# A change to a kernel

A Trainium2 kernel in raw Bass. Each change is traced through the code before it is run; then its result is given, and at the end why.

## The inputs

From the reference program:

~~~python
kernel_name = 'mk_gnn_resnorm_d4_gnn_r32_dc1c43'
~~~

The reference program's inputs, by name, type and shape:

~~~text
x: float32 [3125, 32]
src: int32 [53125]
dst: int32 [53125]
edge_attr_2: float32 [53125, 2]
L0_gnn_W_gat: float32 [32, 128]
L0_gnn_attn_l: float32 [4, 32]
L0_gnn_attn_r: float32 [4, 32]
L0_gnn_W_ih: float32 [96, 128]
L0_gnn_W_hh: float32 [96, 32]
L0_gnn_b_ih: float32 [96]
L0_gnn_b_hh: float32 [96]
L1_gnn_lambda_max: float32 [1]
L1_gnn_cheb_W: float32 [96, 32]
L1_gnn_cheb_b: float32 [32]
L1_gnn_src_W: float32 [32, 32]
L1_gnn_src_b: float32 [32]
L1_gnn_dst_W: float32 [32, 32]
L1_gnn_dst_b: float32 [32]
L1_gnn_attn: float32 [1, 32]
L2_gnn_weight: float32 [4, 4, 32, 32]
L3_gnn_beta: float32 [1]
~~~

## The kernel

This version passes the check below. Parts that the changes do not touch are left out, as marked.

~~~python
from contextlib import ExitStack
import concourse.bass as bass
from concourse import mybir
F32 = mybir.dt.float32
I32 = mybir.dt.int32
BF16 = mybir.dt.bfloat16
F16 = mybir.dt.float16
ALU = mybir.AluOpType
ACT = mybir.ActivationFunctionType
X_AXIS = mybir.AxisListType.X
BIG = 1.0e30
TINY = 1.0e-30
# ... lines 13 to 15 left out
class Count:
    def __init__(self, n=0):
        self.n = n
        self.reg = None
        self.per = 0
    def up(self, k=1):
        self.n += k
        return self.at()
    def at(self, ahead=0):
        if self.reg is None:
            return self.n + ahead
        return self.reg * self.per + (self.n + ahead)
    def enter(self, reg, per):
        self.reg, self.per, self.first = reg, per, self.n
    def leave(self, turns):
        assert self.n - self.first == self.per, (self.n - self.first, self.per)
        self.n = self.first + self.per * turns
        self.reg = None
def gnn_kernel(nc, x, src, dst, edge_attr, W_gat, attn_l, attn_r, W_ih, W_hh, b_ih, b_hh,
               lambda_max, cheb_W, cheb_b, src_W, src_b, dst_W, dst_b, attn, weight, beta, out):
    N, D = x.shape
    E = src.shape[0]
    H = attn_l.shape[0]
    P = 128
    NP = 125
    J = N // NP
    T = E // NP
    L = 25
    CH = T // L
    TURNS = (CH - 3) // 2
    HG = D + 1
    C0 = H * HG + H
    C1 = HG + 1
    W0 = D + 2 * H
    KV, KU = weight.shape[1], weight.shape[0]
    K2 = KU * KV
# ... lines 52 to 57 left out
    BANK = 512
    LS = 5
    SLOTS = L // LS
    ACT_HOT = [(c, t) for c in range(SLOTS) for t in range(LS) if t == 4 or (t == 3 and c % 2 == 0)]
    SLOT = 16
    with ExitStack() as ctx:
        def sb(name, shape, dt=F32):
            return ctx.enter_context(nc.sbuf_tensor(name, shape, dt))
        def sem(name):
            return ctx.enter_context(nc.semaphore(name))
        def dram(name, shape, dt=F32):
            return nc.dram_tensor(name, shape, dt, kind="Internal").ap()
        tab0_dram = dram("tab0_dram", (N, W0))
        tab_cheb_dram = [dram("tab_cheb0_dram", (N, D)), dram("tab_cheb1_dram", (N, D))]
        tab_fsrc_dram = dram("tab_fsrc_dram", (N, D))
        tab_fdst_dram = dram("tab_fdst_dram", (N, D))
        tab_y_dram = dram("tab_y_dram", (N, K2 * D))
        tab_x3_dram = dram("tab_x3_dram", (N, HG))
# ... lines 76 to 78 left out
        scan0_dram = dram("scan0_dram", (P * T, C0))
        scan1_dram = dram("scan1_dram", (P * T, C1))
        scanD_dram = dram("scanD_dram", (P * T, D))
        dst_i = sb("dst_i", [NP, T], I32)
        fence = sb("fence", [P, 2])
        same = sb("same", [NP, T])
        ident = sb("ident", [P, P])
        ones = sb("ones", [P, P])
# ... lines 87 to 94 left out
        node_f = sb("node_f", [NP, J])
        base_i = sb("base_i", [P, 1], I32)
        base_f = sb("base_f", [NP, 1])
        row_of = sb("row_of", [P, J], I32)
# ... lines 99 to 103 left out
        nodew = sb("nodew", [NP, 13, J])
        idx = sb("idx", [P, 2, L], I32)
        rows = sb("rows", [P, 2, L * W0])
        scan = sb("scan", [P, 2, L * C0])
        edges_d = sb("edges_d", [P, T * D])
        samec = sb("samec", [NP, 2, L])
        brk = sb("brk", [NP, L])
        mrun = sb("mrun", [NP, 2, H, L + 1])
        logit = sb("logit", [NP, H, L])
        rw = sb("rw", [NP, 2, 2, H, L])
        prod = sb("prod", [NP, L, D])
# ... lines 115 to 120 left out
        X = sb("X", [NP, J, D])
        agg = sb("agg", [P, J, C0])
        aggn = sb("aggn", [NP, J, P])
        bigT = sb("bigT", [P, J * NP])
# ... lines 125 to 155 left out
        ps = ctx.enter_context(nc.psum_tensor("ps", [P, 8, 512], F32))
# ... lines 157 to 161 left out
        starts_cleared = sem("starts_cleared")
        vec_done = sem("vec_done")
        vec_for_pe = sem("vec_for_pe")
        pe_for_vec = sem("pe_for_vec")
        group_in_psum = sem("group_in_psum")
        group_copied = sem("group_copied")
        vec_for_act = sem("vec_for_act")
        act_for_vec = sem("act_for_vec")
        vec_for_sync = sem("vec_for_sync")
# ... lines 171 to 177 stand in the diff
        local_in = sem("local_in")
        agg_in = sem("agg_in")
        idx_in = [sem("idx_in0"), sem("idx_in1")]
# ... lines 181 to 187 stand in the diff
        slot_used = sem("slot_used")
        sources_ready = sem("sources_ready")
        parts_ready = sem("parts_ready")
        onehot_ready = sem("onehot_ready")
        act_onehot_ready = sem("act_onehot_ready")
        half_hot_ready = sem("half_hot_ready")
        onehot_used = sem("onehot_used")
        out_stored = sem("out_stored")
        src_grid = src.rearrange("(p t) -> p t", t=T)
# ... lines 197 to 214 stand in the diff
                    c.enter(turn, per)
                step(2, 0, turn * (2 * L) + 2 * L)
                step(3, 1, turn * (2 * L) + 3 * L)
# ... lines 218 to 223 stand in the diff
            .rearrange("p (s t c) -> p s t c", s=SLOTS, t=LS)
        hots = [t.bitcast(BF16)[0:NP, i * N:(i + 1) * N]
                for t, i in [(scan[:, :, :].rearrange("p b c -> p (b c)"), 0),
                             (scan[:, :, :].rearrange("p b c -> p (b c)"), 1),
# ... lines 228 to 231 left out
        with nc.Block() as block:
            @block.sync
            def _(sp):
                vec_sync, scanned = Count(), Count()
                gathered = [Count(), Count()]
# ... lines 237 to 266 left out
                flat = starts32_dram.rearrange("(p t) c -> p (t c)", t=T)
                for a in range(0, T * D, 2 * L * C0):
                    sp.dma_start(flat[:, a:a + 2 * L * C0], whole).then_inc(starts_cleared, SLOT)
                def store_table(a, t):
                    sp.wait_ge(vec_for_sync, vec_sync.up())
                    sp.dma_start(nodes(a), t).then_inc(table_stored, SLOT)
                def load_edges(a, width, lots):
# ... lines 274 to 280 stand in the diff
                        if gathered[b].n or k >= 2:
                            sp.wait_ge(rows_in[b], gathered[b].at())
                        sp.dma_start(idx[0:NP, b, :], src_grid[:, bass.ds(t0, L)]).then_inc(idx_in[b], SLOT)
                        gathered[b].up(SLOT * L)
# ... lines 285 to 309 stand in the diff
                    sp.dma_start(tab_y_dram.rearrange("(p j) c -> p j c", j=J)[:, a:a + LS, :],
                                 products[:, a:a + LS, :]).then_inc(products_stored, SLOT)
                def load_indices(turn0, first):
                    for c in range(SLOTS):
                        if not first:
                            sp.wait_ge(slot_in[c], slot_n[c].up(SLOT * LS))
                        sp.dma_start(idx[0:NP, 0, c * LS:(c + 1) * LS], dst_grid[:, bass.ds(turn0 + c * LS, LS)])\
                            .then_inc(slot_idx_in[c], SLOT)
                slot_n = [Count() for c in range(SLOTS)]
                load_indices(0, True)
                with sp.Fori(0, CH - 1) as turn:
                    for c in slot_n:
                        c.enter(turn, SLOT * LS)
# ... lines 323 to 330 stand in the diff
                for b in range(2):
                    sp.wait_ge(scan_stored[b], len(ORDER) * SLOT * ((CH + 1 - b) // 2))
                sp.wait_ge(table_stored, 7 * SLOT)
                sp.wait_ge(scattered, (3 * J + len(ORDER)) * SLOT)
            @block.gpsimd
            def _(pool):
                vec_pool, used = Count(), Count()
                loaded = [Count(), Count()]
                put = Count()
                fences = Count()
                stored = [Count(), Count()]
# ... lines 342 to 363 left out
                def gather(o, table, index, s):
                    pool.indirect_dma_start(o, None, table, bass.IndirectOffsetOnAxis(index, 0)).then_inc(s, SLOT)
# ... lines 366 to 370 left out
                    for j in range(J):
                        scatter(a, start_i[:, j:j + 1], scat[:, j, 0:c], E - 1)
# ... lines 373 to 386 stand in the diff
                            .then_inc(fence_done, 1)
# ... lines 388 to 395 stand in the diff
                    pool.wait_ge(vec_for_pool, vec_pool.up())
                    scatter(scan_dram, mend_put_i[:, 0:1], mended[:, 0:C], E - 1)
                    pool.wait_ge(scattered, put.at())
                    for j in range(J):
# ... lines 400 to 406 stand in the diff
                pool.wait_ge(starts_cleared, SLOT * (1 + T * D // (2 * L * C0)))
                scatter_starts(starts4_dram, H)
                run_pass("gat")
# ... lines 410 to 415 left out
                gather(first_row[:, 0:D], tab_fdst_dram, first_i[:, 0:1], first_in)
                run_pass("gatv2")
# ... lines 418 to 447 stand in the diff
                gather(first_row[:, 0:D], tab_xn_dram, first_i[:, 0:1], first_in)
                run_pass("agnn")
            @block.tensor
            def _(pe):
                operand, group, copied = Count(), Count(), Count()
                def in_groups(product, groups=GROUPS):
                    for tiles in groups:
# ... lines 455 to 457 left out
                        for a, j in enumerate(tiles):
                            ins = product(ps[:, n % 2, :], a, j)
                        ins.then_inc(group_in_psum, 1)
# ... lines 461 to 463 left out
                def tile_T(t, j):
                    return t[:, j * NP:(j + 1) * NP]
# ... lines 466 to 472 stand in the diff
                    pe.wait_ge(vec_for_pe, operand.up())
                    for h in range(heads):
                        ins = pe.matmul(ps[0:NP, 6, h * NP:(h + 1) * NP], ones[0:NP, 0:NP], diag[:, h, :],
                                        start=True, stop=True)
                    ins.then_inc(pe_for_vec, 1)
                    pe.wait_ge(vec_for_pe, operand.up())
                    for h in range(heads):
                        ins = pe.transpose(ps[0:NP, 7, h * NP:(h + 1) * NP], cross[:, h * NP:(h + 1) * NP],
# ... lines 481 to 483 left out
                    for h in range(heads):
                        at = (L - 1) * C + h * HG
                        ins = pe.matmul(ps[0:NP, 6, h * HG:(h + 1) * HG], crossT[:, h, :],
                                        scan[0:NP, 0, at:at + HG], start=True, stop=True)
                    ins.then_inc(pe_for_vec, 1)
                def sum_into_sources():
                    hot, act_hot, part = Count(), Count(), Count()
                    def turn_of(begin, end):
                        for c in range(SLOTS):
                            pe.wait_ge(parts_ready, part.up())
                            for t in range(LS):
# ... lines 495 to 498 left out
                                for at in range(0, N, BANK):
                                    n = min(BANK, N - at)
                                    ins = pe.matmul(ps[0:3 * D, at // BANK, 0:n], parts[:, c, t, :],
# ... lines 502 to 530 left out
                for j in range(J):
                    ins = pe.matmul(ps[0:NP, 3, j * 2 * H:(j + 1) * 2 * H], tile_T(smallT, j)[0:D, :], w_lr[:, :],
# ... lines 533 to 574 left out
            def _(act):
                group, arg, value = Count(), Count(), Count()
                def copy_groups(place, source, func=ACT.Copy, groups=GROUPS):
                    for tiles in groups:
                        bank = ps[:, group.n % 2, :]
                        act.wait_ge(group_in_psum, group.up())
                        nc.scalar.activation(place(tiles), source(bank, len(tiles)), func)\
                            .then_inc(group_copied, 1)
# ... lines 583 to 613 stand in the diff
                            groups=[[j] for j in range(J)])
                sources, half, hot_used = Count(), Count(), Count(-L)
                def one_hots(first):
                    act.wait_ge(sources_ready, sources.up())
                    for c in range(SLOTS):
                        for t in range(LS):
# ... lines 620 to 628 left out
                            if not first or c:
                                act.wait_ge(onehot_used, hot_used.at(L - LS))
# ... lines 631 to 633 left out
                with act.Fori(0, CH - 1) as turn:
                    for c, per in ((sources, 1), (half, len(ACT_HOT)), (hot_used, L)):
                        c.enter(turn, per)
                    one_hots(False)
                copy_groups(lambda tiles: work2[:, tiles[0]:tiles[-1] + 1, :],
# ... lines 639 to 652 stand in the diff
                def per_node(slot):
                    return nodew[:, slot, :]
                def over(a, n):
                    return a.unsqueeze(len(a.shape)).broadcast_to(list(a.shape) + [n])
                def settle():
                    vec.wait_ge(vec_done, own.up())
                vec.memset(scan[:, :, :], 0.0).then_inc(scan_cleared, 1)
# ... lines 660 to 675 left out
                for i in range(2):
                    ins = vec.tensor_scalar(diag[:, i, :], ident[0:NP, 0:NP], ends[:, i:i + 1], None, ALU.mult)
# ... lines 678 to 685 left out
                for h in range(H):
                    ins = vec.tensor_copy(w_gatBD[h * D:(h + 1) * D, h * D:(h + 1) * D],
# ... lines 688 to 711 left out
                upto = edges_d[0:NP, 0:J * NP].rearrange("p (j q) -> p j q", j=J)
# ... lines 713 to 728 left out
                vec.tensor_copy(tab[0:NP, :, D:W0], lr).then_inc(vec_for_sync, 1)
                flat = work[:, :, :].rearrange("p j c -> p (j c)")[:, 0:T]
                vec.tensor_scalar(flat, dst_i[:, :], ends[:, 0:1], None, ALU.is_equal).then_inc(vec_done, 1)
                settle()
                vec.tensor_reduce(ends[:, 2:3], flat, X_AXIS, ALU.add).then_inc(vec_done, 1)
                settle()
                vec.scalar_tensor_tensor(ends[:, 3:4], ends[:, 2:3], -1.0, base_f[:, :], ALU.add, ALU.add)\
                    .then_inc(vec_done, 1)
# ... lines 737 to 748 stand in the diff
                vec.wait_ge(vec_for_pe, 4)
                vec.tensor_copy(nodew[:, PREV, 1:J], nodew[:, CUM, 0:J - 1])
                vec.wait_ge(pe_for_vec, pe_n.up())
                vec.tensor_copy(nodew[:, PREV, 0:1], ps[0:NP, 4, 2 * NP:2 * NP + 1]).then_inc(vec_done, 1)
                settle()
                vec.tensor_tensor(per_node(DEG), per_node(CUM), per_node(PREV), ALU.subtract).then_inc(vec_done, 1)
# ... lines 755 to 769 left out
                def fill_edges(width, at, filled=vec_done):
# ... lines 771 to 773 left out
                    vec.tensor_copy(ed[:, 0, :], first_row[0:NP, at:at + width]).then_inc(vec_done, 1)
                    settle()
                    for c in range(width):
                        ins = vec.tensor_tensor_scan(ed[:, :, c], same[:, :], ed[:, :, c], 0.0, ALU.mult, ALU.add)
# ... lines 778 to 804 stand in the diff
                        vec.tensor_copy(mrun[:, b, 0:heads, 0:1], mrun[:, 1 - b, 0:heads, L:L + 1])
                        for h in range(heads):
                            ins = vec.tensor_tensor_scan(mrun[:, b, h, 1:L + 1], brk[:, :], logit[:, h, :],
                                                         mrun[:, 1 - b, h, L:L + 1], ALU.add, ALU.max)
                        ins.then_inc(vec_done, 1)
                        settle()
                        m_now, m_before = mrun[:, b, 0:heads, 1:L + 1], mrun[:, b, 0:heads, 0:L]
                        vec.tensor_tensor(rw[:, b, 1, 0:heads, :], logit[:, 0:heads, :], m_now, ALU.subtract)
                        vec.tensor_tensor(rw[:, b, 0, 0:heads, :], m_before, m_now, ALU.subtract).then_inc(vec_done, 1)
                        settle()
# ... lines 815 to 833 stand in the diff
                    ins.then_inc(vec_for_pe, 1)
                    cr = cross[:, 0:heads * NP].rearrange("p (h q) -> p h q", h=heads)
# ... lines 836 to 864 left out
                    vec.tensor_tensor(mended[0:NP, 0:heads * HG], mended[0:NP, 0:heads * HG],
                                      ps[0:NP, 6, 0:heads * HG], ALU.add).then_inc(vec_for_pool, 1)
                    vec.wait_ge(agg_in, agg_n.up(J * SLOT))
                def finish_sums():
                    vec.wait_ge(pe_for_vec, pe_n.up())
                    vec.wait_ge(local_in, local_n.up(SLOT))
                    vec.tensor_tensor(mended[0:NP, 0:D], local[0:NP, 0:D], ps[0:NP, 6, 0:D], ALU.add)\
# ... lines 872 to 887 stand in the diff
                    rd = rden[:, :, 0:heads]
                    vec.tensor_scalar(rd, a[:, :, :, D], TINY, None, ALU.max).then_inc(vec_done, 1)
# ... lines 890 to 892 left out
                    vec.tensor_tensor(rd, rd, over(per_node(SOME), heads), ALU.mult).then_inc(vec_done, 1)
                    settle()
                    return a[:, :, :, 0:D], over(rd, D)
                def layer_norm(ready=vec_done):
# ... lines 897 to 905 left out
                    vec.tensor_reduce(per_node(RSTD), work[:, :, :], X_AXIS, ALU.add).then_inc(vec_done, 1)
                    settle()
                    vec.tensor_scalar(per_node(RSTD), per_node(RSTD), 1.0 / D, LN_EPS, ALU.mult, ALU.add)\
                        .then_inc(vec_for_act, 1)
                    vec.wait_ge(act_for_vec, act_n.up())
                    vec.reciprocal(per_node(RSTD), per_node(RSTD)).then_inc(vec_done, 1)
                    settle()
                    vec.tensor_tensor(X[:, :, :], X[:, :, :], over(per_node(RSTD), D), ALU.mult)\
# ... lines 914 to 920 stand in the diff
                def gat_logits(r, t0):
                    ed = edges_d[0:NP, bass.ds(t0 * H, L * H)].rearrange("p (t h) -> p h t", h=H)
                    vec.tensor_tensor(logit[:, :, :], r[:, :, D:D + H].rearrange("p t h -> p h t"), ed, ALU.add)\
# ... lines 924 to 946 left out
                vec.tensor_scalar(work2[:, :, :], work[:, :, :], 0.0, None, ALU.min).then_inc(vec_for_act, 1)
                vec.wait_ge(act_for_vec, act_n.up())
# ... lines 949 to 951 left out
                vec.scalar_tensor_tensor(X[:, :, :], work[:, :, :], -1.0, X[:, :, :], ALU.add, ALU.add)\
                    .then_inc(vec_done, 1)
# ... lines 954 to 960 stand in the diff
                vec.tensor_scalar(work2[:, :, :], X[:, :, :], scal[:, 4:5], None, ALU.mult).then_inc(vec_done, 1)
                settle()
                vec.scalar_tensor_tensor(aggn[:, :, D:2 * D], work[:, :, :], scal[:, 3:4], work2[:, :, :],
                                         ALU.mult, ALU.add).then_inc(vec_done, 1)
                settle()
# ... lines 966 to 971 stand in the diff
                settle()
                vec.scalar_tensor_tensor(aggn[:, :, 2 * D:3 * D], work[:, :, :], scal[:, 5:6], work2[:, :, :],
# ... lines 974 to 978 left out
                def gatv2_logits(r, t0):
# ... lines 980 to 988 left out
                    vec.tensor_reduce(logit[:, 0, :], prod[:, :, :], X_AXIS, ALU.add).then_inc(vec_done, 1)
# ... lines 990 to 994 left out
                vec.tensor_tensor(X[:, :, :], X[:, :, :], work[:, :, :], ALU.add).then_inc(vec_done, 1)
# ... lines 996 to 1002 stand in the diff
                    for i in range(KU):
                        centre, width = -1.0 + 2.0 * i / (KU - 1), 2.0 / (KU - 1)
                        ins = vec.tensor_scalar(tent[:, :, :, i],
                                                attr[:, bass.ds(t0, L), :].rearrange("p t c -> p c t"),
                                                centre, 1.0 / width, ALU.subtract, ALU.mult)
                    ins.then_inc(vec_done, 1)
# ... lines 1009 to 1029 left out
                    for c in range(SLOTS):
                        slot = slots[0:NP, c, :].rearrange("p (t k f) -> p t k f", k=K2, f=D)
                        msg = prod[:, c * LS:(c + 1) * LS, :]
                        vec.wait_ge(slot_in[c], slot_n[c].up(SLOT * LS))
# ... lines 1034 to 1052 stand in the diff
                                act_made.up()
                                continue
                            made.up()
                            if not first or c:
# ... lines 1057 to 1067 stand in the diff
                    spline_turn(turn * L + L, False)
                for c, per in per_turn:
                    c.leave(CH - 1)
                vec.wait_ge(onehot_used, T)
# ... lines 1072 to 1139 left out
def kernel(**inputs):
# ... lines 1141 to 1150 left out
    shape = inputs["x"].shape
# ... lines 1152 to 1155 left out
~~~

## The check

Each version is built for the chip and then run in the instruction-level simulator with its race detector on. The run must end, and the outputs must be finite and agree with the reference within bounds. A version can fail by a data race, a semaphore race, a deadlock, NaN or inf, wrong values, a read of memory that it has not written, or a refusal by the build. The simulator fills memory that was never written with NaN and refuses most reads of bytes that still belong to an earlier tile.

## Change 1, to the kernel above

~~~diff
--- before.py
+++ after.py
@@ -171,7 +171,7 @@
         vec_for_pool = sem("vec_for_pool")
         products_stored = sem("products_stored")
         table_stored = sem("table_stored")
-        dst_rows_in = sem("dst_rows_in")
+        dst_rows_in = [sem(f"dst_rows_in{i}") for i in range(4)]
         scattered = sem("scattered")
         first_in = sem("first_in")
         edges_in = sem("edges_in")
@@ -181,7 +181,9 @@
         rows_in = [sem("rows_in0"), sem("rows_in1")]
         fence_done = sem("fence_done")
         rows_used = sem("rows_used")
+        keep_ready = sem("keep_ready")
         chunk_scanned = sem("chunk_scanned")
+        rows_turned = sem("rows_turned")
         scan_stored = [sem("scan_stored0"), sem("scan_stored1")]
         slot_in = [sem(f"slot_in{c}") for c in range(SLOTS)]
         slot_idx_in = [sem(f"slot_idx_in{c}") for c in range(SLOTS)]
@@ -197,18 +199,12 @@
         dst_grid = dst.rearrange("(p t) -> p t", t=T)
         def nodes(a):
             return a.rearrange("(p j) c -> p (j c)", j=J)
-        PASSES = {
-            "gat": (tab0_dram, W0, scan0_dram, C0, H),
-            "cheb0": (tab_cheb_dram[0], D, scanD_dram, D, 0),
-            "cheb1": (tab_cheb_dram[1], D, scanD_dram, D, 0),
-            "gatv2": (tab_fsrc_dram, D, scan1_dram, C1, 1),
-            "agnn": (tab_x3_dram, HG, scan1_dram, C1, 1),
-        }
-        ORDER = list(PASSES)
-        def chunks(eng, counts, step):
+        def chunks(eng, counts, step, between=None):
             before = [c.n for c, per in counts]
             step(0, 0, 0)
             step(1, 1, L)
+            if between:
+                between()
             counts = [(c, c.n - n if per is None else per) for (c, per), n in zip(counts, before)]
             with eng.Fori(0, TURNS) as turn:
                 for c, per in counts:
@@ -218,6 +214,19 @@
             for c, per in counts:
                 c.leave(TURNS)
             step(CH - 1, 0, (CH - 1) * L)
+        PASSES = {
+            "gat": (tab0_dram, W0, scan0_dram, C0, H),
+            "cheb0": (tab_cheb_dram[0], D, scanD_dram, D, 0),
+            "cheb1": (tab_cheb_dram[1], D, scanD_dram, D, 0),
+            "gatv2": (tab_fsrc_dram, D, scan1_dram, C1, 1),
+            "agnn": (tab_x3_dram, HG, scan1_dram, C1, 1),
+        }
+        ORDER = list(PASSES)
+        def scan_views(name):
+            C = max(PASSES[name][4], 0) * HG or D
+            free = edges_d[0:NP, T * H:] if name == "gat" else bigT[0:NP, :]
+            z = [free[:, b * C * L:(b + 1) * C * L].rearrange("p (c t) -> p c t", t=L) for b in range(2)]
+            return z, free[:, 2 * C * L:3 * C * L].rearrange("p (c t) -> p c t", t=L), C
         products = edges_d[0:NP, 0:J * K2 * D].rearrange("p (j c) -> p j c", j=J)
         slots = edges_d[:, 0:SLOTS * LS * K2 * D].rearrange("p (s c) -> p s c", s=SLOTS)
         parts = agg[0:NP, :, :].rearrange("p j c -> p (j c)").bitcast(BF16)[:, 0:SLOTS * LS * 3 * D]\
@@ -274,7 +283,7 @@
                     sp.wait_ge(scattered, lots * SLOT)
                     sp.dma_start(edges_d[:, 0:T * width], a.rearrange("(p t) c -> p (t c)", t=T))\
                         .then_inc(edges_in, SLOT)
-                def run_pass(name):
+                def run_pass(name, between=None):
                     table, width, scan_dram, C, heads = PASSES[name]
                     grid = scan_dram.rearrange("(p t) c -> p (t c)", t=T)
                     def step(k, b, t0):
@@ -285,25 +294,24 @@
                         if k >= 2:
                             store(b, t0 - 2 * L)
                     def store(b, t0):
-                        sp.wait_ge(chunk_scanned, scanned.up())
+                        sp.wait_ge(rows_turned, scanned.up())
                         sp.dma_start(grid[:, bass.ds(t0 * C, L * C)], scan[:, b, 0:L * C])\
                             .then_inc(scan_stored[b], SLOT)
-                    chunks(sp, [(gathered[0], SLOT * L), (gathered[1], SLOT * L), (scanned, 2)], step)
+                    chunks(sp, [(gathered[0], SLOT * L), (gathered[1], SLOT * L), (scanned, 2)], step,
+                           between)
                     store(1, (CH - 2) * L)
                     store(0, (CH - 1) * L)
                 tabf = tab[:, :, :].rearrange("p j c -> p (j c)")
                 scatf = scat[:, :, :].rearrange("p j c -> p (j c)")
                 store_table(tab0_dram, tabf[0:NP, :])
-                load_edges(starts4_dram, H, J)
-                run_pass("gat")
+                run_pass("gat", lambda: load_edges(starts4_dram, H, J))
                 store_table(tab_cheb_dram[0], tabf[0:NP, 0:J * D])
                 run_pass("cheb0")
                 store_table(tab_cheb_dram[1], tabf[0:NP, 0:J * D])
                 run_pass("cheb1")
                 store_table(tab_fsrc_dram, tabf[0:NP, 0:J * D])
                 store_table(tab_fdst_dram, scatf[0:NP, :])
-                load_edges(starts32_dram, D, 2 * J + 3)
-                run_pass("gatv2")
+                run_pass("gatv2", lambda: load_edges(starts32_dram, D, 2 * J + 3))
                 copied = 7 * len(GROUPS)
                 for a in range(0, J, LS):
                     sp.wait_ge(group_copied, copied + a + LS)
@@ -323,8 +331,7 @@
                     load_indices(turn * L + L, False)
                 store_table(tab_x3_dram, tabf[0:NP, 0:J * HG])
                 store_table(tab_xn_dram, scatf[0:NP, :])
-                load_edges(starts32_dram, D, 3 * J + 4)
-                run_pass("agnn")
+                run_pass("agnn", lambda: load_edges(starts32_dram, D, 3 * J + 4))
                 sp.wait_ge(vec_for_sync, vec_sync.up())
                 sp.dma_start(nodes(out), X[:, :, :].rearrange("p j c -> p (j c)")).then_inc(out_stored, SLOT)
                 sp.wait_ge(out_stored, SLOT)
@@ -373,14 +380,10 @@
                 def run_pass(name):
                     table, width, scan_dram, C, heads = PASSES[name]
                     n = ORDER.index(name)
-                    if heads:
-                        free, count = rows_used, used
-                    else:
-                        free, count = chunk_scanned, Count(n * CH)
                     def step(k, b, t0):
                         pool.wait_ge(idx_in[b], loaded[b].up(SLOT))
                         if k >= 2:
-                            pool.wait_ge(free, count.up())
+                            pool.wait_ge(rows_used, used.up())
                         if fences.n:
                             pool.wait_ge(fence_done, fences.at())
                         pool.tensor_tensor(fence[:, b:b + 1], ones[:, 0:1], ones[:, 1:2], ALU.add)\
@@ -388,8 +391,8 @@
                         fences.up()
                         for t in range(L):
                             gather(rows[:, b, t * width:(t + 1) * width], table, idx[:, b, t:t + 1], rows_in[b])
-                    chunks(pool, [(loaded[0], SLOT), (loaded[1], SLOT), (count, 2), (fences, 2)], step)
-                    count.up(2)
+                    chunks(pool, [(loaded[0], SLOT), (loaded[1], SLOT), (used, 2), (fences, 2)], step)
+                    used.up(2)
                     for b in range(2):
                         pool.wait_ge(scan_stored[b], stored[b].up(SLOT * ((CH + 1 - b) // 2)))
                     gather(local[:, 0:C], scan_dram, mend_get_i[:, 0:1], local_in)
@@ -400,7 +403,8 @@
                         gather(agg[:, j, 0:C], scan_dram, end_i[:, j:j + 1], agg_in)
                 pool.wait_ge(vec_for_pool, vec_pool.up())
                 for j in range(J):
-                    gather(edges_d[:, j * T:(j + 1) * T].bitcast(I32), dst_grid, row_of[:, j:j + 1], dst_rows_in)
+                    gather(edges_d[:, j * T:(j + 1) * T].bitcast(I32), dst_grid, row_of[:, j:j + 1],
+                           dst_rows_in[j % 4])
                 pool.wait_ge(table_stored, tables.up(SLOT))
                 gather(first_row[:, 0:W0], tab0_dram, first_i[:, 0:1], first_in)
                 pool.wait_ge(vec_for_pool, vec_pool.up())
@@ -418,30 +422,39 @@
                 pool.wait_ge(products_stored, SLOTS * SLOT)
                 idx_n = [Count() for c in range(SLOTS)]
                 slots_used = Count()
-                def gather_slots(first):
-                    for c in range(SLOTS):
-                        pool.wait_ge(slot_idx_in[c], idx_n[c].up(SLOT))
-                        if not first:
-                            pool.wait_ge(slot_used, slots_used.up())
-                        if fences.n:
-                            pool.wait_ge(fence_done, fences.at())
-                        pool.tensor_tensor(fence[:, 0:1], ones[:, 0:1], ones[:, 1:2], ALU.add)\
-                            .then_inc(fence_done, 1)
-                        fences.up()
-                        for t in range(LS):
-                            gather(slots[:, c, t * K2 * D:(t + 1) * K2 * D], tab_y_dram,
-                                   idx[:, 0, c * LS + t:c * LS + t + 1], slot_in[c])
-                gather_slots(True)
+                def gather_slot(c):
+                    for t in range(LS):
+                        gather(slots[:, c, t * K2 * D:(t + 1) * K2 * D], tab_y_dram,
+                               idx[:, 0, c * LS + t:c * LS + t + 1], slot_in[c])
+                def split(c):
+                    high, mid, low = (parts[:, c, :, i * D:(i + 1) * D] for i in range(3))
+                    msg = prod[:, c * LS:(c + 1) * LS, :]
+                    one = ones[0:NP, 0:1].unsqueeze(1).broadcast_to([NP, LS, D])
+                    for out_, a, b_, op in ((high, msg, one, ALU.mult), (msg, msg, high, ALU.subtract),
+                                            (mid, msg, one, ALU.mult), (msg, msg, mid, ALU.subtract)):
+                        pool.tensor_tensor(out_, a, b_, op).then_inc(fence_done, 1)
+                        pool.wait_ge(fence_done, fences.up())
+                    pool.tensor_tensor(low, msg, one, ALU.mult).then_inc(parts_ready, 1)
+                for c in range(SLOTS):
+                    pool.wait_ge(slot_idx_in[c], idx_n[c].up(SLOT))
+                    gather_slot(c)
                 with pool.Fori(0, CH - 1) as turn:
                     for c in idx_n:
                         c.enter(turn, SLOT)
                     slots_used.enter(turn, SLOTS)
-                    fences.enter(turn, SLOTS)
-                    gather_slots(False)
+                    fences.enter(turn, 4 * SLOTS)
+                    for c in range(SLOTS):
+                        pool.wait_ge(slot_idx_in[c], idx_n[c].up(SLOT))
+                        pool.wait_ge(slot_used, slots_used.up())
+                        split(c)
+                        gather_slot(c)
                 for c in idx_n:
                     c.leave(CH - 1)
                 slots_used.leave(CH - 1)
                 fences.leave(CH - 1)
+                for c in range(SLOTS):
+                    pool.wait_ge(slot_used, slots_used.up())
+                    split(c)
                 pool.wait_ge(vec_for_sync, 7)
                 scatter_starts(starts32_dram, D)
                 pool.wait_ge(table_stored, tables.up(2 * SLOT))
@@ -466,7 +479,7 @@
                 def mend(name):
                     table, width, scan_dram, C, heads = PASSES[name]
                     if heads == 0:
-                        pe.wait_ge(chunk_scanned, (ORDER.index(name) + 1) * CH)
+                        pe.wait_ge(rows_turned, (ORDER.index(name) + 1) * CH)
                         pe.matmul(ps[0:NP, 6, 0:C], carry_qp[:, :], scan[0:NP, 0, (L - 1) * C:L * C],
                                   start=True, stop=True).then_inc(pe_for_vec, 1)
                         return
@@ -583,31 +596,73 @@
                 def apply(func, t):
                     act.wait_ge(vec_for_act, arg.up())
                     nc.scalar.activation(t, t, func).then_inc(act_for_vec, 1)
+                    value.up()
                 def columns(tiles):
                     return slice(tiles[0] * NP, (tiles[-1] + 1) * NP)
-                def softmax_pass(heads):
+                scanned, stored = Count(), [Count(), Count()]
+                gathered = [Count(), Count()]
+                def turn_rows(k, b, C, z):
+                    act.wait_ge(chunk_scanned, scanned.up())
+                    if stored[b].n or k >= 2:
+                        act.wait_ge(scan_stored[b], stored[b].at())
+                    stored[b].up(SLOT)
+                    rows_ = scan[0:NP, b, 0:L * C].rearrange("p (t c) -> p t c", c=C)
+                    n = z.shape[1]
+                    return rows_[:, :, 0:n], z.rearrange("p c t -> p t c"), rows_[:, :, n:C]
+                def softmax_pass(name):
+                    table, width, scan_dram, C, heads = PASSES[name]
+                    z, keep, n = scan_views(name)
                     def step(k, b, t0):
+                        gathered[b].up(SLOT * L)
                         apply(ACT.Exp, rw[:, b, :, 0:heads, :])
-                    chunks(act, [(arg, 2)], step)
+                        act.wait_ge(act_for_vec, value.at())
+                        nc.scalar.activation(
+                            keep.rearrange("p (h g) t -> p h g t", g=HG)[:, :, :, 1:L],
+                            rw[:, b, 0, 0:heads, 1:L].unsqueeze(2).broadcast_to([NP, heads, HG, L - 1]),
+                            ACT.Copy).then_inc(keep_ready, 1)
+                        to, of, maxima = turn_rows(k, b, C, z[b])
+                        nc.scalar.activation(maxima, mrun[:, b, 0:heads, 1:L + 1].rearrange("p h t -> p t h"),
+                                             ACT.Copy)
+                        nc.scalar.activation(to, of, ACT.Copy).then_inc(rows_turned, 1)
+                    chunks(act, [(arg, 2), (value, 2), (scanned, 2), (stored[0], SLOT), (stored[1], SLOT),
+                                 (gathered[0], SLOT * L), (gathered[1], SLOT * L)], step)
                     apply(ACT.Exp, cross[:, 0:heads * NP + heads])
+                def sum_pass(name):
+                    z, keep, n = scan_views(name)
+                    def step(k, b, t0):
+                        act.wait_ge(rows_in[b], gathered[b].up(SLOT * L))
+                        nc.scalar.activation(z[b], rows[0:NP, b, 0:L * D].rearrange("p (t c) -> p c t", c=D),
+                                             ACT.Copy).then_inc(rows_used, 1)
+                        act.wait_ge(vec_for_act, arg.up())
+                        nc.scalar.activation(keep[:, :, 1:L],
+                                             samec[:, b, 1:L].unsqueeze(1).broadcast_to([NP, D, L - 1]),
+                                             ACT.Copy).then_inc(act_for_vec, 1)
+                        value.up()
+                        to, of, _ = turn_rows(k, b, D, z[b])
+                        nc.scalar.activation(to, of, ACT.Copy).then_inc(rows_turned, 1)
+                    chunks(act, [(arg, 2), (value, 2), (scanned, 2), (stored[0], SLOT), (stored[1], SLOT),
+                                 (gathered[0], SLOT * L), (gathered[1], SLOT * L)], step)
                 def layer_norm():
                     apply(ACT.Sqrt, nodew[:, 7, :])
                 copy_groups(lambda tiles: smallT[0:D, columns(tiles)], lambda bank, n: bank[0:D, 0:n * NP])
                 apply(ACT.Sqrt, nodew[:, 4, :])
-                softmax_pass(H)
+                softmax_pass("gat")
                 copy_groups(lambda tiles: bigT[:, columns(tiles)], lambda bank, n: bank[:, 0:n * NP])
                 copy_groups(lambda tiles: aggn[:, tiles[0]:tiles[-1] + 1, :].rearrange("p j c -> p (j c)"),
                             lambda bank, n: bank[0:NP, 0:n * P])
                 act.wait_ge(group_copied, group.n)
                 nc.scalar.activation(aggn[:, :, 0:2 * D], aggn[:, :, 0:2 * D], ACT.Sigmoid).then_inc(act_for_vec, 1)
+                value.up()
                 apply(ACT.Tanh, work[:, :, :])
                 apply(ACT.Exp, work2[:, :, :])
                 layer_norm()
+                sum_pass("cheb0")
+                sum_pass("cheb1")
                 copy_groups(lambda tiles: bigT[0:3 * D, columns(tiles)], lambda bank, n: bank[0:3 * D, 0:n * NP])
                 copy_groups(lambda tiles: smallT[0:D, columns(tiles)], lambda bank, n: bank[0:D, 0:n * NP], ACT.Relu)
                 copy_groups(lambda tiles: aggn[:, tiles[0]:tiles[-1] + 1, 0:2 * D],
                             lambda bank, n: bank[0:NP, 0:n * 2 * D].rearrange("p (j c) -> p j c", j=n))
-                softmax_pass(1)
+                softmax_pass("gatv2")
                 layer_norm()
                 copy_groups(lambda tiles: smallT[0:D, columns(tiles)], lambda bank, n: bank[0:D, 0:n * NP])
                 copy_groups(lambda tiles: products[:, tiles[0], :], lambda bank, n: bank[0:NP, :],
@@ -639,14 +694,14 @@
                             lambda bank, n: bank[0:NP, 0:n * D].rearrange("p (j c) -> p j c", j=n))
                 layer_norm()
                 apply(ACT.Sqrt, nodew[:, 7, :])
-                softmax_pass(1)
+                softmax_pass("agnn")
                 apply(ACT.Exp, nodew[:, 0:2, :])
                 layer_norm()
             @block.vector
             def _(vec):
                 own = Count()
                 pe_n, group_n, act_n = Count(), Count(), Count()
-                gathered, stored = [Count(), Count()], [Count(), Count()]
+                gathered = [Count(), Count()]
                 scanned = Count()
                 edges_n, first_n, local_n, agg_n = Count(), Count(), Count(), Count()
                 CUM, PREV, DEG, SOME, DINV, DSOME, MEAN, RSTD, RN, ROW, CNT, TMP, SELF = range(13)
@@ -737,12 +792,12 @@
                 settle()
                 vec.tensor_copy(mend_get_i[0:NP, :], ends[:, 3:4])
                 vec.tensor_copy(mend_put_i[0:NP, :], ends[:, 3:4])
-                vec.wait_ge(dst_rows_in, J * SLOT)
-                there = edges_d[0:NP, 0:J * T].bitcast(I32).rearrange("p (j t) -> p j t", j=J)
-                upto = edges_d[0:NP, 0:J * T].rearrange("p (j t) -> p j t", j=J)
-                vec.tensor_tensor(upto, there, over(node_f[:, :], T), ALU.is_le).then_inc(vec_done, 1)
-                settle()
-                vec.tensor_reduce(per_node(CNT), upto, X_AXIS, ALU.add).then_inc(vec_done, 1)
+                for j in range(J):
+                    vec.wait_ge(dst_rows_in[j % 4], SLOT * (j // 4 + 1))
+                    there = edges_d[0:NP, j * T:(j + 1) * T]
+                    ins = vec.tensor_scalar(there, there.bitcast(I32), node_f[:, j:j + 1], 0.0, ALU.is_le, ALU.add,
+                                            accum_out=nodew[:, CNT, j:j + 1])
+                ins.then_inc(vec_done, 1)
                 settle()
                 vec.scalar_tensor_tensor(per_node(CUM), per_node(ROW), float(T), per_node(CNT), ALU.mult, ALU.add)\
                     .then_inc(vec_for_pe, 1)
@@ -778,27 +833,23 @@
                     ins.then_inc(filled, 1)
                     if filled is vec_done:
                         settle()
-                def scan_rows(b, C, cols, keep, source):
-                    z = scan[0:NP, b, 0:L * C].rearrange("p (t c) -> p t c", c=C)
-                    if scanned.n:
-                        vec.wait_ge(chunk_scanned, scanned.at())
-                    for c in range(cols):
-                        at = (L - 1) * C + c
-                        ins = vec.tensor_tensor_scan(z[:, :, c], keep(c), source(z, c),
-                                                     scan[0:NP, 1 - b, at:at + 1], ALU.mult, ALU.add)
-                    ins.then_inc(chunk_scanned, 1)
+                def start_scans(name):
+                    z, keep, n = scan_views(name)
+                    vec.memset(z[1][:, :, L - 1:L], 0.0)
+                    vec.memset(keep[:, :, 0:1], 0.0)
+                    vec.memset(mrun[:, 1, :, L:L + 1], -BIG).then_inc(vec_done, 1)
+                    settle()
+                def scan_chunk(z, keep, b):
+                    flat = z[b].rearrange("p c t -> p (c t)")
+                    vec.tensor_tensor_scan(flat, keep.rearrange("p c t -> p (c t)"), flat, 0.0,
+                                           ALU.mult, ALU.add).then_inc(chunk_scanned, 1)
                     scanned.up()
-                def buffer_free(k, b):
-                    if stored[b].n or k >= 2:
-                        vec.wait_ge(scan_stored[b], stored[b].at())
-                    stored[b].up(SLOT)
                 def softmax_pass(name, logits):
                     table, width, scan_dram, C, heads = PASSES[name]
-                    vec.memset(mrun[:, 1, :, L:L + 1], -BIG).then_inc(vec_done, 1)
-                    settle()
+                    z, keep, n = scan_views(name)
+                    start_scans(name)
                     def step(k, b, t0):
                         r = rows[0:NP, b, 0:L * width].rearrange("p (t w) -> p t w", w=width)
-                        z = scan[0:NP, b, 0:L * C].rearrange("p (t c) -> p t c", c=C)
                         vec.wait_ge(rows_in[b], gathered[b].up(SLOT * L))
                         vec.tensor_scalar(brk[:, :], same[:, bass.ds(t0, L)], -1.0, BIG, ALU.add, ALU.mult)
                         logits(r, t0)
@@ -815,19 +866,28 @@
                         vec.tensor_tensor(rw[:, b, 0, 0:heads, :], rw[:, b, 0, 0:heads, :],
                                           brk[:, :].unsqueeze(1).broadcast_to([NP, heads, L]), ALU.add)\
                             .then_inc(vec_for_act, 1)
-                        buffer_free(k, b)
-                        zh = z[:, :, 0:heads * HG].rearrange("p t (h g) -> p t h g", g=HG)
-                        vec.tensor_copy(z[:, :, heads * HG:C], m_now.rearrange("p h t -> p t h"))
+                        zh = z[b].rearrange("p (h g) t -> p h g t", g=HG)
                         vec.wait_ge(act_for_vec, act_n.up())
-                        w = rw[:, b, 1, 0:heads, :].rearrange("p h t -> p t h")
-                        vec.tensor_copy(zh[:, :, :, D], w)
-                        vec.tensor_tensor(zh[:, :, :, 0:D], over(w, D),
-                                          r[:, :, 0:D].unsqueeze(2).broadcast_to([NP, L, heads, D]), ALU.mult)\
-                            .then_inc(rows_used, 1)
-                        vec.wait_ge(rows_used, used.up())
-                        scan_rows(b, C, heads * HG, lambda c: rw[:, b, 0, c // HG, :], lambda z, c: z[:, :, c])
+                        w = rw[:, b, 1, 0:heads, :]
+                        vec.tensor_tensor(zh[:, :, 0:D, :], w.unsqueeze(2).broadcast_to([NP, heads, D, L]),
+                                          r[:, :, 0:D].rearrange("p t f -> p f t").unsqueeze(1)
+                                          .broadcast_to([NP, heads, D, L]), ALU.mult).then_inc(rows_used, 1)
+                        vec.tensor_copy(zh[:, :, D, :], w).then_inc(vec_done, 1)
+                        settle()
+                        used.up()
+                        if scanned.n:
+                            vec.wait_ge(chunk_scanned, scanned.at())
+                        for h in range(heads):
+                            one_head = slice(h * HG, (h + 1) * HG)
+                            ins = vec.scalar_tensor_tensor(z[b][:, one_head, 0], z[1 - b][:, one_head, L - 1],
+                                                           rw[:, b, 0, h, 0:1], z[b][:, one_head, 0],
+                                                           ALU.mult, ALU.add)
+                        ins.then_inc(vec_done, 1)
+                        settle()
+                        vec.wait_ge(keep_ready, kept.up())
+                        scan_chunk(z, keep, b)
                     chunks(vec, [(gathered[0], SLOT * L), (gathered[1], SLOT * L), (own, None), (act_n, 2),
-                                 (stored[0], SLOT), (stored[1], SLOT), (used, 2), (scanned, 2)], step)
+                                 (kept, 2), (used, 2), (scanned, 2)], step)
                     for h in range(heads):
                         ins = vec.tensor_scalar(diag[:, h, :], ident[0:NP, 0:NP], mrun[:, 0, h, L:L + 1], None,
                                                 ALU.mult)
@@ -872,16 +932,21 @@
                         .then_inc(vec_for_pool, 1)
                     vec.wait_ge(agg_in, agg_n.up(J * SLOT))
                 def sum_pass(name):
+                    z, keep, n = scan_views(name)
+                    start_scans(name)
                     def step(k, b, t0):
-                        r = rows[0:NP, b, 0:L * D].rearrange("p (t w) -> p t w", w=D)
                         vec.tensor_scalar(samec[:, b, :], same[:, bass.ds(t0, L)], 1.0, None, ALU.mult)\
-                            .then_inc(vec_done, 1)
+                            .then_inc(vec_for_act, 1)
+                        gathered[b].up(SLOT * L)
+                        vec.wait_ge(act_for_vec, act_n.up())
+                        vec.wait_ge(chunk_scanned, scanned.at())
+                        vec.scalar_tensor_tensor(z[b][:, :, 0], z[1 - b][:, :, L - 1], samec[:, b, 0:1],
+                                                 z[b][:, :, 0], ALU.mult, ALU.add).then_inc(vec_done, 1)
                         settle()
-                        buffer_free(k, b)
-                        vec.wait_ge(rows_in[b], gathered[b].up(SLOT * L))
-                        scan_rows(b, D, D, lambda c: samec[:, b, :], lambda z, c: r[:, :, c])
-                    chunks(vec, [(gathered[0], SLOT * L), (gathered[1], SLOT * L), (own, None),
-                                 (stored[0], SLOT), (stored[1], SLOT), (scanned, 2)], step)
+                        scan_chunk(z, keep, b)
+                    chunks(vec, [(gathered[0], SLOT * L), (gathered[1], SLOT * L), (own, None), (act_n, 2),
+                                 (scanned, 2)], step)
+                    used.up(CH)
                     finish_sums()
                 def divide(heads):
                     a = agg[0:NP, :, 0:heads * HG].rearrange("p j (h g) -> p j h g", g=HG)
@@ -914,7 +979,7 @@
                         .then_inc(ready, 1)
                     if ready is vec_done:
                         settle()
-                used = Count()
+                used, kept = Count(), Count()
                 tabD = tab[:, :, :].rearrange("p j c -> p (j c)")[0:NP, 0:J * D].rearrange("p (j c) -> p j c", c=D)
                 tabG = tab[:, :, :].rearrange("p j c -> p (j c)")[0:NP, 0:J * HG].rearrange("p (j c) -> p j c", c=HG)
                 fill_edges(H, D + H)
@@ -954,7 +1019,6 @@
                 settle()
                 layer_norm()
                 vec.tensor_copy(aggn[:, :, 0:D], X[:, :, :])
-                vec.memset(bigT[3 * D:3 * D + 1, :], 1.0)
                 vec.tensor_tensor(tabD, X[:, :, :], over(per_node(DINV), D), ALU.mult).then_inc(vec_for_sync, 1)
                 sum_pass("cheb0")
                 vec.tensor_tensor(work[:, :, :], agg[0:NP, :, 0:D], over(per_node(DSOME), D), ALU.mult)
@@ -966,6 +1030,7 @@
                 vec.tensor_tensor(tabD, aggn[:, :, D:2 * D], over(per_node(DINV), D), ALU.mult)\
                     .then_inc(vec_for_sync, 1)
                 sum_pass("cheb1")
+                vec.memset(bigT[3 * D:3 * D + 1, :], 1.0)
                 vec.tensor_tensor(work[:, :, :], agg[0:NP, :, 0:D], over(per_node(DSOME), D), ALU.mult)
                 vec.scalar_tensor_tensor(work2[:, :, :], aggn[:, :, D:2 * D], scal[:, 6:7], X[:, :, :],
                                          ALU.mult, ALU.subtract).then_inc(vec_done, 1)
@@ -996,7 +1061,7 @@
                 settle()
                 layer_norm(vec_for_pe)
                 for b in range(2):
-                    vec.wait_ge(scan_stored[b], stored[b].n)
+                    vec.wait_ge(scan_stored[b], len(ORDER[:-1]) * SLOT * ((CH + 1 - b) // 2))
                 slot_n = [Count() for c in range(SLOTS)]
                 hot_used = Count(-LS)
                 def spline_turn(t0, first):
@@ -1034,19 +1099,10 @@
                         vec.tensor_tensor(slot, slot, over(basis[:, c * LS:(c + 1) * LS, :], D), ALU.mult)\
                             .then_inc(vec_done, 1)
                         settle()
+                        if not first:
+                            vec.wait_ge(parts_ready, split_n.up())
                         vec.tensor_reduce(msg, slot.rearrange("p t k f -> p t f k"), X_AXIS, ALU.add)\
                             .then_inc(slot_used, 1)
-                        vec.wait_ge(slot_used, slots_used.up())
-                        high, mid, low = (parts[:, c, :, i * D:(i + 1) * D] for i in range(3))
-                        vec.tensor_copy(high, msg).then_inc(vec_done, 1)
-                        settle()
-                        vec.tensor_tensor(msg, msg, high, ALU.subtract).then_inc(vec_done, 1)
-                        settle()
-                        vec.tensor_copy(mid, msg).then_inc(vec_done, 1)
-                        settle()
-                        vec.tensor_tensor(msg, msg, mid, ALU.subtract).then_inc(vec_done, 1)
-                        settle()
-                        vec.tensor_copy(low, msg).then_inc(parts_ready, 1)
                         for t in range(LS):
                             hot_used.up()
                             if (c, t) in ACT_HOT:
@@ -1057,11 +1113,11 @@
                                 vec.wait_ge(onehot_used, hot_used.at())
                             vec.tensor_scalar(hots[t], nodes16[:, :], srcc[:, c, t:t + 1], None, ALU.is_equal)\
                                 .then_inc(onehot_ready, 1)
-                slots_used, made, act_made = Count(), Count(), Count()
+                split_n, made, act_made = Count(), Count(), Count()
                 before = own.n
                 spline_turn(0, True)
                 with vec.Fori(0, CH - 1) as turn:
-                    per_turn = [(slots_used, SLOTS), (made, L - len(ACT_HOT)), (act_made, len(ACT_HOT)), (hot_used, L), (own, own.n - before)] + \
+                    per_turn = [(split_n, SLOTS), (made, L - len(ACT_HOT)), (act_made, len(ACT_HOT)), (hot_used, L), (own, own.n - before)] + \
                         [(c, SLOT * LS) for c in slot_n]
                     for c, per in per_turn:
                         c.enter(turn, per)
~~~

### Trace

**Step 1. Diff inventory.**
- `dst_rows_in` becomes four semaphores; `keep_ready` and `rows_turned` are new.
- `chunks` gains `between`. `scan_views` places z[0], z[1] and keep in `edges_d[T*H:]` for gat, and in `bigT` otherwise.
- SP: `load_edges` moves behind the first two index steps; stores wait on `rows_turned`.
- Pool: every pass gates on `rows_used`; the `dst` row gathers rotate over four semaphores; the spline split moves here and the spline fences go.
- PE: the cheb mend waits on `rows_turned`.
- ACT: builds keep, transposes `scan` out of z, and gets `sum_pass`.
- Vector: counts per j with `accum_out`, runs one flat scan per chunk, and waits on `parts_ready` before reusing `prod`.

**Step 2. Sizes.** `bigT[3*D:...]` and the 3D-row products fit D=32, HG=33. Clearing `T*D` in pieces of `2*L*C0`, with H=4 and C0=136, gives pieces of 6800. T=425 makes 13600, exactly two pieces, and CH=17 is odd, giving TURNS=7 and 2+14+1=17 chunks. `products_stored` at `SLOTS*SLOT` fits J=25, N=3125. These values are inferred from the code. gat needs 1700+3·132·25=11600 columns of 13600. The others need at most 3·33·25=2475 of bigT's 3125. The views fit.

**Step 3. Softmax on ACT and Vector.** Could ACT overwrite keep while Vector scans? Keep for k+1 follows the Exp of k+1, whose `vec_for_act` Vector issues after scan k, with settled work between. Could Vector overwrite `mrun[:, b]` or `z[b]` under ACT's turn of k? Vector reaches k+2 only past `act_for_vec` of k+1, which ACT's strict FIFO queue places after turn k. The carry reads z[1-b] column L-1; at k=0 that is z[1], zeroed by `start_scans`. Keep column 0 is zeroed too, so rows of the flat scan do not mix. `maxima` is `rows_[:, :, 132:136]`, four wide, and 33:34 for one head. Shapes agree.

**Step 4. Storage cycle.** ACT at chunk k waits for `scan_stored[b]` of k-2. SP issues that store in its step k after `rows_turned` k-2. No cycle. The first overwrite of `scan`, which was the zero source of the clear, follows `starts_cleared`, the scatter, `load_edges` and Vector's fill. Moving `load_edges` behind steps 0 and 1 blocks nobody: those steps only load indices.

**Step 5. sum_pass.** ACT writes z[0], waits `vec_for_act`, writes keep, then waits `chunk_scanned`. Only after that does it write z[1] at k=1, so Vector's zero carry of k=0 is read in time. At k+2, z[b] is rewritten after scan k+1, which used its last column. `rows_used` stands at 17 after gat (15 waits plus `used.up(2)`); cheb0's k=2 wait is 18, met by ACT's first release. Vector adds `used.up(CH)`. The cheb mend waits for 34 and 51 `rows_turned`, matching 17 per pass. The later ones-row memset follows PE's mend and hence ACT's last turn.

**Step 6. Spline split.** Turn 0: Vector reduces slot 0 and increments `slot_used`; Pool splits and raises `parts_ready` to 1; PE proceeds. Turn 1, c=0: Vector waits `parts_ready` 1 before rewriting `msg`; a middle turn n waits 5n+c+1; the last ends at 5·16=80, with 85 splits produced including the five after the loop. Could `parts[:, c]` be overwritten under PE? Vector's preceding one-hots waited on `onehot_used` through the slot before them, past the old use of that c. Each Pool op waits for its predecessor through `fence_done`, four counted increments per split, which matches `4 * SLOTS`. `prod` and `parts` are SBUF, so Pool may use them. The dropped fences guarded no visible data: `slot_idx_in` still precedes the gathers.

**Step 7. The dst row gathers.** Before, all 25 used one semaphore and the reader waited for `J * SLOT` = 400, the full total. Now Pool runs

`gather(edges_d[:, j * T:(j + 1) * T].bitcast(I32), dst_grid, row_of[:, j:j + 1], dst_rows_in[j % 4])`

for 25 rows with no wait inside the loop. Semaphore 0 gets j=0,4,8,...,24, seven DMAs and 112 increments; semaphores 1 to 3 get six each and 96. Vector runs

`vec.wait_ge(dst_rows_in[j % 4], SLOT * (j // 4 + 1))`

so at j=0 it waits for 16 on semaphore 0, at j=4 for 32, at j=24 for 112.

Is the 16 necessarily from gather 0? Pool can already have issued gather 4 on the same semaphore, since nothing throttles it. The Trainium skill's DMA page says up to 16 engines increment independently, and that with two DMAs in flight on one semaphore the later one's early completions can fill the earlier one's count. It asks for one semaphore per in-flight slot, and says that two DMAs on a queue are not ordered in completion. For example, 15 increments of gather 0 and one of gather 4 meet the wait while a share of row block 0 has not landed. Four lanes only move the ambiguity from j+1 to j+4.

Does any line close it? Vector sends nothing back to Pool between the gathers; the next printed Pool wait is after the loop. Not closed. Only each semaphore's last wait (j=21 to 24) asks for its full total.

**Step 8. Contrast with neighbouring semaphores.** `idx_in`, `scan_stored` and `slot_idx_in` keep one load or store outstanding per semaphore; `rows_in` and `slot_in` wait for the whole batch. `table_stored` for two tables is awaited with `up(2 * SLOT)`. None of these awaits a prefix of an unthrottled series.

**Step 9. The count itself.** `is_le` then `add` with 0.0, with `accum_out` to `nodew[:, CNT, j:j+1]`, is an in-place operation of equal 4-byte elements. The pointer scalar is `[NP, 1]`. Arithmetic is right once the data is there. A premature read would also be a data race on `edges_d`, but it is a consequence of the ambiguous wait.

**Step 10. Forecast.** The scan restructuring and the Pool split close on printed lines. The remaining fault sits early, before the gat pass: partial waits on a semaphore that several in-flight DMAs increment. The detector should report that different increments can meet the wait, before or together with the dependent read. The remaining doubt is whether the simulator treats Pool's gathers on one queue as completing in order.

Verdict before the run: it fails with a semaphore race (chance of passing: 23 in 100).

### Result

The version failed with a semaphore race.

~~~text
SemaphoreRace: DVE (I-5418) waits for semaphore $117 dst_rows_in0 >= 16, which can be met by Pool (I-477) (incremented it to 16) and also by Pool (I-537) (incremented it to 96): on hardware the wait may pass after either.
~~~

## Trying a fix

Step 7 found this. DVE I-5418 is the j=0 wait for 16 on `dst_rows_in0`; Pool I-477 is likely gather 0 and I-537, at 96, gather 20. A repair must keep each semaphore to one gather in flight, so Pool waits before reusing one.

~~~diff
--- before.py
+++ after.py
@@ -404,4 +404,6 @@
                 pool.wait_ge(vec_for_pool, vec_pool.up())
                 for j in range(J):
+                    if j >= 4:
+                        pool.wait_ge(dst_rows_in[j % 4], SLOT * (j // 4))
                     gather(edges_d[:, j * T:(j + 1) * T].bitcast(I32), dst_grid, row_of[:, j:j + 1],
                            dst_rows_in[j % 4])
~~~

Gather 4 is now issued after all 16 increments of gather 0, and so on for each lane, so every prefix wait of Pool and Vector counts finished gathers only. Pool waits for DMAs already issued, so no cycle arises, and the finals stay 112 and 96. The four lanes and the counts per j remain. The risk is a second fault in the reworked scans, the Pool split or `accum_out`, which the early stop hid. Chance of passing: 73 in 100.

The patched version passed the check.

The pass confirms that the added Pool waits close the race and showed no second fault; the patched version was not run on a chip. The patch cures it, leaving at most four gathers in flight instead of 25 issued freely. "A repair must keep each semaphore to one gather in flight, so Pool waits before reusing one" is false: several may be in flight on one if every wait asks for its full total, and where each gather has its own semaphore Pool reuses none and need not wait. Matching I-477 and I-537 to gathers is inferred.

## Why change 1 failed

The deciding rule stands in the Trainium skill's DMA page: a DMA's increments come from engines that finish independently, so two DMAs in flight on one semaphore can fill each other's count. A wait for part of a total is then safe only where the later DMA's increments are ordered after it, or after the increments that it counted. The kernel before the change waited once for `J * SLOT` = 400, the full total.

A chip could be harmed: by the DMA page, Vector could read `edges_d` bytes not yet landed and miscount `CNT`. That is not run.

The trace in hindsight. The forecast was right. Step 7 decided it, with 112 increments on semaphore 0 and 96 on the others recounted correctly.

Step 6 is false in "a middle turn n waits 5n+c+1": with its own numbering, where turn 1, c=0 waits for 1, the value is 5(n-1)+c+1. Its last value, 80 of 85, is right. Step 6 is also too wide in "Each Pool op waits for its predecessor": that holds inside one split, while the first operation of the next split does not wait for `low`. The two work on different slots, so nothing is harmed.

Step 4 is false in "those steps only load indices": in gatv2 and agnn they also wait on `rows_in[b]`, since `gathered[b].n` is nonzero; those gathers belong to earlier passes.

Step 2 inferred its sizes from partly unprinted code. The first result settles step 10's doubt: the checker does not take Pool's gathers as completing in order. The pass of the patched version bears out step 10's view that the scans and the Pool split close.

To carry over. When one wait for a full DMA total is split into waits for parts of it, check that the increments of every later DMA on the same semaphore are ordered after the wait, or after the increments that it counts. Otherwise the wait must count those DMAs in full too, or they need another semaphore.
